# Compact results buffer for the first expert layer: separate send and gather addresses in route0, with a smaller y0 in experts0 and build

A Trainium2 kernel in raw Bass, reviewed for correctness before it was run.

## The reference

~~~python
import numpy as np
import jax
import jax.numpy as jnp
def _softmax(x, axis=-1):
    return jax.nn.softmax(x, axis=axis)
def _gelu(x):
    return jax.nn.gelu(x, approximate=True)
def _silu(x):
    return jax.nn.silu(x)
def _sigmoid(x):
    return jax.nn.sigmoid(x)
def _layernorm(x, axis=-1, eps=1e-05):
    m = jnp.mean(x, axis=axis, keepdims=True)
    v = jnp.var(x, axis=axis, keepdims=True)
    return (x - m) / jnp.sqrt(v + eps)
def _scatter_add(tgt, idx, src, axis=0):
    return tgt.at[idx].add(src)
def _segment_sum(src, seg, n):
    return jax.ops.segment_sum(src, seg, n)
kernel_name = 'mk_adj_ffn_d2_adj_r2_ecdef1'
def setup_inputs(seed: int=0):
    np.random.seed(seed)
    _w = jnp.asarray
    def _rec_inputs():
        import jax
        import jax.numpy as jnp
        _gk = jax.random.key(seed)
        x = -0.0002928 + 1 * jax.random.normal(jax.random.fold_in(_gk, 1), (4096, 256), jnp.float32)
        _a = jax.random.bernoulli(jax.random.fold_in(_gk, 2), 0.000488281, (4096, 4096))
        _a = jnp.logical_or(_a, jnp.swapaxes(_a, -1, -2))
        _a = jnp.logical_or(_a, jnp.eye(4096, dtype=bool))
        _af = _a.astype(jnp.float32)
        _af = _af * jax.random.uniform(jax.random.fold_in(_gk, 3), (4096, 4096), jnp.float32, 0.05, 1)
        adj = _af
        return (x, adj)
    x, adj = _rec_inputs()
    def _L0_gnn_setup():
        import jax, jax.numpy as jnp
        import numpy as np
        def _bin_sign(v):
            return jnp.sign(v)
        def _bin_sign_z(v):
            return jnp.maximum(jnp.sign(v), 0.0)
        key = jax.random.key(seed)
        k1, k2, k3 = jax.random.split(key, 3)
        N, D_IN, D_OUT = (4096, 256, 256)
        x = jax.random.normal(k1, (N, D_IN), dtype=jnp.float32)
        support = jax.random.uniform(k2, (N, N), dtype=jnp.float32)
        weight = jax.random.normal(k3, (D_OUT, D_IN), dtype=jnp.float32)
        return {'x': x, 'support': support, 'weight': weight}
    _L0_gnn_all = _L0_gnn_setup()
    _L0_gnn_in = {k: v for k, v in _L0_gnn_all.items() if k in ('weight',)}
    del _L0_gnn_all
    def _L0_ffn_setup():
        import jax, jax.numpy as jnp
        import numpy as np
        TOP_K = 6
        CAP_FACTOR = 2.0
        key = jax.random.key(seed)
        ks = jax.random.split(key, 9)
        B, S, D, F, E, SH = (4, 1024, 256, 128, 64, 2)
        return {'x': jax.random.normal(ks[0], (B, S, D), jnp.float32), 'router_w': jax.random.normal(ks[1], (E, D), jnp.float32) * 0.02, 'bias': jnp.zeros((E,), jnp.float32), 'shared_w_gate': jax.random.normal(ks[2], (SH, F, D), jnp.float32) * 0.02, 'shared_w_up': jax.random.normal(ks[3], (SH, F, D), jnp.float32) * 0.02, 'shared_w_down': jax.random.normal(ks[4], (SH, D, F), jnp.float32) * 0.02, 'w_gate': jax.random.normal(ks[5], (E, F, D), jnp.float32) * 0.02, 'w_up': jax.random.normal(ks[6], (E, F, D), jnp.float32) * 0.02, 'w_down': jax.random.normal(ks[7], (E, D, F), jnp.float32) * 0.02}
    _L0_ffn_all = _L0_ffn_setup()
    _L0_ffn_in = {k: v for k, v in _L0_ffn_all.items() if k in ('router_w', 'bias', 'shared_w_gate', 'shared_w_up', 'shared_w_down', 'w_gate', 'w_up', 'w_down')}
    del _L0_ffn_all
    def _L1_gnn_setup():
        import jax, jax.numpy as jnp
        import numpy as np
        IN_F = 256
        OUT_F = 256
        N = 4096
        key = jax.random.key(seed)
        k1, k2, k3 = jax.random.split(key, 3)
        x = jax.random.normal(k1, (N, IN_F), dtype=jnp.float32)
        graph = jax.random.uniform(k2, (N, N), dtype=jnp.float32)
        std = float(np.sqrt(2.0 / (IN_F + OUT_F)))
        weight = jax.random.normal(k3, (IN_F, OUT_F), dtype=jnp.float32) * std
        bias = jnp.zeros((OUT_F,), dtype=jnp.float32)
        return {'x': x, 'graph': graph, 'weight': weight, 'bias': bias}
    _L1_gnn_all = _L1_gnn_setup()
    _L1_gnn_in = {k: v for k, v in _L1_gnn_all.items() if k in ('weight', 'bias')}
    del _L1_gnn_all
    def _L1_ffn_setup():
        import jax, jax.numpy as jnp
        import numpy as np
        B, S, D, F, E, K = (64, 256, 256, 1024, 8, 2)
        key = jax.random.key(seed)
        k0, k1, k2, k3 = jax.random.split(key, 4)
        x = jax.random.normal(k0, (B, S, D), dtype=jnp.float32)
        Wr = jax.random.normal(k1, (D, E), dtype=jnp.float32) * D ** (-0.5)
        br = jnp.zeros((E,), dtype=jnp.float32)
        W1 = jax.random.normal(k2, (E, D, F), dtype=jnp.float32) * D ** (-0.5)
        b1 = jnp.zeros((E, F), dtype=jnp.float32)
        W2 = jax.random.normal(k3, (E, F, D), dtype=jnp.float32) * F ** (-0.5)
        b2 = jnp.zeros((E, D), dtype=jnp.float32)
        return {'x': x, 'Wr': Wr, 'br': br, 'W1': W1, 'b1': b1, 'W2': W2, 'b2': b2}
    _L1_ffn_all = _L1_ffn_setup()
    _L1_ffn_in = {k: v for k, v in _L1_ffn_all.items() if k in ('Wr', 'br', 'W1', 'b1', 'W2', 'b2')}
    del _L1_ffn_all
    return {'x': x, 'adj': adj, 'L0_gnn_weight': _L0_gnn_in['weight'], 'L0_ffn_router_w': _L0_ffn_in['router_w'], 'L0_ffn_bias': _L0_ffn_in['bias'], 'L0_ffn_shared_w_gate': _L0_ffn_in['shared_w_gate'], 'L0_ffn_shared_w_up': _L0_ffn_in['shared_w_up'], 'L0_ffn_shared_w_down': _L0_ffn_in['shared_w_down'], 'L0_ffn_w_gate': _L0_ffn_in['w_gate'], 'L0_ffn_w_up': _L0_ffn_in['w_up'], 'L0_ffn_w_down': _L0_ffn_in['w_down'], 'L1_gnn_weight': _L1_gnn_in['weight'], 'L1_gnn_bias': _L1_gnn_in['bias'], 'L1_ffn_Wr': _L1_ffn_in['Wr'], 'L1_ffn_br': _L1_ffn_in['br'], 'L1_ffn_W1': _L1_ffn_in['W1'], 'L1_ffn_b1': _L1_ffn_in['b1'], 'L1_ffn_W2': _L1_ffn_in['W2'], 'L1_ffn_b2': _L1_ffn_in['b2']}
def reference(x, adj, L0_gnn_weight, L0_ffn_router_w, L0_ffn_bias, L0_ffn_shared_w_gate, L0_ffn_shared_w_up, L0_ffn_shared_w_down, L0_ffn_w_gate, L0_ffn_w_up, L0_ffn_w_down, L1_gnn_weight, L1_gnn_bias, L1_ffn_Wr, L1_ffn_br, L1_ffn_W1, L1_ffn_b1, L1_ffn_W2, L1_ffn_b2):
    import jax
    import jax.numpy as jnp
    def _L0_gnn_ref(x, support, weight):
        import jax, jax.numpy as jnp
        import numpy as np
        def _bin_sign(v):
            return jnp.sign(v)
        def _bin_sign_z(v):
            return jnp.maximum(jnp.sign(v), 0.0)
        bw = _bin_sign(weight)
        ba = _bin_sign_z(x)
        xw = ba @ bw.T
        out = support @ xw
        return jax.nn.relu(out)
    def _L0_ffn_ref(x, router_w, bias, shared_w_gate, shared_w_up, shared_w_down, w_gate, w_up, w_down):
        import jax, jax.numpy as jnp
        import numpy as np
        TOP_K = 6
        CAP_FACTOR = 2.0
        B, S, D = x.shape
        E = router_w.shape[0]
        K = TOP_K
        N = B * S
        C = max(1, int(N * K * CAP_FACTOR / E))
        router_logits = jnp.einsum('bsd,ed->bse', x, router_w) + bias
        hg = jnp.einsum('bsd,efd->bsef', x, shared_w_gate)
        hu = jnp.einsum('bsd,efd->bsef', x, shared_w_up)
        shared_out = jnp.einsum('bsef,edf->bsd', jax.nn.silu(hg) * hu, shared_w_down)
        shared_out = shared_out / shared_w_gate.shape[0]
        router_probs = jax.nn.softmax(router_logits, axis=-1)
        topk_p, topk_i = jax.lax.top_k(router_probs, K)
        topk_p = topk_p / (jnp.sum(topk_p, axis=-1, keepdims=True) + 1e-09)
        x_flat = x.reshape(N, D)
        flat_e = topk_i.reshape(-1)
        flat_g = topk_p.reshape(-1)
        token_ids = jnp.repeat(jnp.arange(N), K)
        order = jnp.argsort(flat_e)
        se = flat_e[order]
        st = token_ids[order]
        sg = flat_g[order]
        M = se.shape[0]
        pos = jnp.arange(M)
        is_first = jnp.concatenate([jnp.ones((1,), bool), se[1:] != se[:-1]])
        group_starts = jax.lax.cummax(pos * is_first.astype(pos.dtype))
        slot = pos - group_starts
        valid = slot < C
        safe_slot = jnp.where(valid, slot, C)
        expert_in = jnp.zeros((E, C + 1, D), x.dtype).at[se, safe_slot].set(x_flat[st])
        expert_gate = jnp.zeros((E, C + 1), x.dtype).at[se, safe_slot].set(sg)
        expert_tok = jnp.full((E, C + 1), N, jnp.int32).at[se, safe_slot].set(st.astype(jnp.int32))
        expert_mask = jnp.zeros((E, C + 1), bool).at[se, safe_slot].set(valid)
        expert_in = expert_in[:, :C]
        expert_gate = expert_gate[:, :C]
        expert_tok = expert_tok[:, :C]
        expert_mask = expert_mask[:, :C]
        hg = jnp.einsum('ecd,efd->ecf', expert_in, w_gate)
        hu = jnp.einsum('ecd,efd->ecf', expert_in, w_up)
        expert_out = jnp.einsum('ecf,edf->ecd', jax.nn.silu(hg) * hu, w_down)
        fm = expert_mask.reshape(-1)
        dst = jnp.where(fm, expert_tok.reshape(-1), N)
        fg = jnp.where(fm, expert_gate.reshape(-1), jnp.zeros((), x.dtype))
        sparse = jax.ops.segment_sum(fg[:, None] * expert_out.reshape(-1, D), dst, num_segments=N + 1)[:N]
        return shared_out + sparse.reshape(B, S, D)
    def _L1_gnn_ref(x, graph, weight, bias):
        import jax, jax.numpy as jnp
        import numpy as np
        IN_F = 256
        OUT_F = 256
        N = 4096
        gt = graph.T
        deg = jnp.sum(gt, axis=1)
        d_inv_sqrt = deg ** (-0.5)
        norm = d_inv_sqrt[:, None] * gt * d_inv_sqrt[None, :]
        h = x @ weight
        y = norm @ h + bias
        return y
    def _L1_ffn_ref(x, Wr, br, W1, b1, W2, b2):
        import jax, jax.numpy as jnp
        import numpy as np
        B, S, D, F, E, K = (64, 256, 256, 1024, 8, 2)
        orig_shape = x.shape
        t = x.reshape(-1, orig_shape[-1])
        logits = t @ Wr + br
        gates = jax.nn.softmax(logits, axis=-1)
        top_vals, top_idx = jax.lax.top_k(gates, K)
        top_vals = top_vals / top_vals.sum(axis=-1, keepdims=True)
        onehot = jax.nn.one_hot(top_idx, E, dtype=t.dtype)
        combine = jnp.einsum('tk,tke->te', top_vals, onehot)
        out = jnp.zeros_like(t)
        for e in range(E):
            h = jax.nn.relu(t @ W1[e] + b1[e])
            y = h @ W2[e] + b2[e]
            out = out + combine[:, e:e + 1] * y
        return out.reshape(orig_shape)
    x = x + _L0_gnn_ref(_layernorm(x, axis=-1), adj, L0_gnn_weight)
    x = x + _L0_ffn_ref(_layernorm(x, axis=-1)[None], L0_ffn_router_w, L0_ffn_bias, L0_ffn_shared_w_gate, L0_ffn_shared_w_up, L0_ffn_shared_w_down, L0_ffn_w_gate, L0_ffn_w_up, L0_ffn_w_down)[0]
    x = x + _L1_gnn_ref(_layernorm(x, axis=-1), adj, L1_gnn_weight, L1_gnn_bias)
    x = x + _L1_ffn_ref(_layernorm(x, axis=-1)[None], L1_ffn_Wr, L1_ffn_br, L1_ffn_W1, L1_ffn_b1, L1_ffn_W2, L1_ffn_b2)[0]
    return x
_drawn_inputs = setup_inputs
def setup_inputs(seed=0):
    import zlib
    import numpy as np
    out = dict(_drawn_inputs(seed))
    spreads = {'L0_ffn_bias': (0.0, 0.8),
     'L1_gnn_bias': (0.0, 0.8),
     'L1_ffn_br': (0.0, 0.8),
     'L1_ffn_b1': (0.0, 2.0),
     'L1_ffn_b2': (0.0, 0.8)}
    factors = {'L0_ffn_router_w': 8.0,
     'L0_ffn_shared_w_gate': 8.0,
     'L0_ffn_shared_w_up': 8.0,
     'L0_ffn_shared_w_down': 8.0,
     'L0_ffn_w_gate': 8.0,
     'L0_ffn_w_up': 8.0,
     'L0_ffn_w_down': 8.0}
    for name, (base, spread) in spreads.items():
        noise = np.random.default_rng([zlib.crc32(name.encode()), seed]).standard_normal(out[name].shape)
        drawn = base * np.exp(spread * noise) if base else spread * noise
        out[name] = jnp.asarray(drawn.astype(out[name].dtype))
    for name, factor in factors.items():
        out[name] = (out[name] * factor).astype(out[name].dtype)
    return out
~~~

## The kernel before

This version passed the check below.

Parts that the change does not touch are left out, as marked.

~~~python
from contextlib import ExitStack
import numpy as np
import concourse.bass as bass
from concourse import mybir
F32 = mybir.dt.float32
F32R = mybir.dt.float32r
BF16 = mybir.dt.bfloat16
I32 = mybir.dt.int32
U32 = mybir.dt.uint32
ACT = mybir.ActivationFunctionType
ALU = mybir.AluOpType
AX = mybir.AxisListType
ds = bass.ds
P = 128
N, D = 4096, 256
NT = N // P
DC = D // P
EPS = 1e-5
E0, F0, K0 = 64, 128, 6
CAP = N * K0 * 2 // E0
RPP = CAP // P
HALF = CAP // 2
SPAN = CAP + HALF
SLOTS0 = E0 * SPAN
SKIP = 1 << 17
E1, F1, K1 = 8, 1024, 2
FB1 = F1 // P
T1 = 256
NT1 = N * K1 // T1 + E1
SLOTS1 = NT1 * T1
QW = 1024
NQ = N // QW
JS = 2
STEPS = NT // JS
RAW = 4
GR = STEPS // RAW
GT = QW // P
class Kernel:
    def __init__(self, nc, ctx):
        self.nc, self.ctx = nc, ctx
    def sem(self, name):
        return self.ctx.enter_context(self.nc.semaphore(name))
def wait_apart(eng, sem, value, passed):
    if not (isinstance(value, int) and value <= 0):
        eng.wait_ge(sem, value)
        eng.sem_inc(passed, 1)
def wait_from(eng, sem, value):
    if not (isinstance(value, int) and value <= 0):
        eng.wait_ge(sem, value)
def passes(eng, count):
    yield 0
    with eng.Fori(1, count) as it:
        yield it
def make_constants(k):
    nc, c = k.nc, k.ctx
    sb = lambda n, s, d: c.enter_context(nc.sbuf_tensor(n, s, d))
# ... lines 57 to 66 left out
def sign_features(k, x_in, w_t, xs0, xs1, y0):
    nc = k.nc
    G = NT // GT
    with ExitStack() as c:
        sb = lambda n, s, d: c.enter_context(nc.sbuf_tensor(n, s, d))
        ps = lambda n, s, d: c.enter_context(nc.psum_tensor(n, s, d))
# ... lines 73 to 84 left out
        with nc.Block() as block:
# ... lines 86 to 107 left out
            def _(dve):
# ... lines 109 to 114 left out
                for g in passes(dve, G):
                    x = k.x[:, ds(g * GT, GT), :]
                    dve.tensor_reduce(total[:], x, AX.X, ALU.add).then_inc(summed, 1)
                    dve.wait_ge(summed, g + 1)
                    dve.tensor_scalar(mean[:], total[:], 1.0 / D, None, ALU.mult).then_inc(averaged, 1)
                    dve.wait_ge(averaged, g + 1)
                    wait_from(dve, turned, g)
# ... lines 122 to 147 left out
def gnn(k, name, graph, features, finish, sum_degrees, fill=None):
    nc = k.nc
    passes = [(f, part) for f in range(len(features)) for part in range(2) if f + part < 2]
    with ExitStack() as c:
        sb = lambda n, s, d: c.enter_context(nc.sbuf_tensor(f"{name}_{n}", s, d))
        ps = lambda n, s, d: c.enter_context(nc.psum_tensor(f"{name}_{n}", s, d))
# ... lines 154 to 167 left out
        with nc.Block() as block:
# ... lines 169 to 194 left out
            def _(dve):
# ... lines 196 to 223 left out
                if sum_degrees:
                    dve.wait_ge(summed, RAW + NQ * STEPS)
                    dve.wait_ge(halfway, NQ * STEPS)
                    dve.tensor_reduce(k.deg[:], sums[:], AX.X, ALU.add).then_inc(finished, 1)
            @block.tensor
            def _(pe):
# ... lines 230 to 272 left out
def spreads(k, name):
    nc = k.nc
    with ExitStack() as c:
        sb = lambda n, s, d: c.enter_context(nc.sbuf_tensor(f"{name}_{n}", s, d))
# ... lines 277 to 279 left out
        with nc.Block() as block:
            @block.vector
            def _(dve):
                for g in range(NQ):
                    dve.tensor_reduce(k.mean[:, g * GT:(g + 1) * GT], k.x[:, g * GT:(g + 1) * GT, :], AX.X, ALU.add).then_inc(summed, 1)
                dve.wait_ge(summed, NQ)
                dve.tensor_scalar(neg[:], k.mean[:], -1.0 / D, None, ALU.mult).then_inc(averaged, 1)
                dve.wait_ge(averaged, 1)
                dve.tensor_scalar(k.mean[:], neg[:], -1.0, None, ALU.mult).then_inc(averaged, 1)
                dve.wait_ge(squared, 4 + NT)
                dve.tensor_scalar(var[:], squares[:], 1.0 / D, EPS, ALU.mult, ALU.add).then_inc(scaled, 1)
            @block.scalar
            def _(act):
# ... lines 293 to 304 left out
def route0(k, router_t, bias, shared, xs0, y0):
    nc = k.nc
    GTR = 4
    TOK = GTR * P
    KG = K0 * GTR
    with ExitStack() as c:
        sb = lambda n, s, d: c.enter_context(nc.sbuf_tensor(f"p3_{n}", s, d))
        ps = lambda n, s, d: c.enter_context(nc.psum_tensor(f"p3_{n}", s, d))
# ... lines 313 to 315 left out
        wsh = sb("wsh", [P, 2, 3 * D], F32)
        zrow = sb("zrow", [P, RPP // 2 * D], F32)
        counted = sb("counted", [P, E0], F32)
        xn = sb("xn", [P, 2, GTR, D], F32)
        xt = sb("xt", [P, 2, DC, TOK], F32)
        logits = sb("logits", [P, NT, E0], F32)
        lg = sb("lg", [P, GTR, E0], F32)
        top = sb("top", [P, GTR, 8], F32)
        topi = sb("topi", [P, GTR, 8], U32)
        tops = sb("tops", [P, NT, K0], F32)
        idx = sb("idx", [P, K0, GTR], F32)
        onehot = sb("onehot", [P, K0, GTR, E0], F32)
        prod = sb("prod", [P, K0, GTR, E0], F32)
        mask = sb("mask", [P, GTR, E0], BF16)
        before = sb("before", [P, GTR + 1, E0], BF16)
        rank = sb("rank", [P, K0, GTR], F32)
        slot = sb("slot", [P, K0, GTR], F32)
        full = sb("full", [P, K0, GTR], F32)
        slot_i = sb("slot_i", [P, 2, K0, GTR], U32)
        sg = sb("sg", [P, 2, TOK], F32)
        hid = sb("hid", [P, 2, TOK], F32)
        es = sb("es", [P, NT, E0], F32)
        z = sb("z", [P, NT], F32)
        t_ps, lg_ps, rank_ps = ps("t_ps", [P, DC, TOK], F32), ps("lg_ps", [P, 512], F32), ps("rank_ps", [P, 512], F32)
        gate_ps, up_ps, down_ps = ps("gate_ps", [P, TOK], F32), ps("up_ps", [P, TOK], F32), ps("down_ps", [P, GTR, D], F32)
        lgv = lg_ps[:, 0:GTR * E0].rearrange("p (t e) -> p t e", e=E0)
        rkv = rank_ps[:, 0:GTR * E0].rearrange("p (t e) -> p t e", e=E0)
        w_loaded, zeroed, zero_out = sem("w_loaded"), sem("zeroed"), sem("zero_out")
        normed, turned, xt_out, logged, ranked, scored = sem("normed"), sem("turned"), sem("xt_out"), sem("logged"), sem("ranked"), sem("scored")
        gated, lifted, silu_out, hidden, lowered, shared_in = sem("gated"), sem("lifted"), sem("silu_out"), sem("hidden"), sem("lowered"), sem("shared_in")
        chain, maxed, masked, slotted, scattered = sem("chain"), sem("maxed"), sem("masked"), sem("slotted"), [sem("scattered0"), sem("scattered1")]
        shifted, exped, totals, rows_known = sem("shifted"), sem("exped"), sem("totals"), sem("rows_known")
        NG = NT // GTR
        LINKS = 9 + GTR
        MASKED = 5 + GTR
        with nc.Block() as block:
            @block.sync
            def _(sp):
                sp.dma_start(wr[:], router_t.rearrange("(c p) e -> p c e", p=P)).then_inc(w_loaded, 16)
                sp.dma_start(bias_sb[:], bias.rearrange("(a e) -> a e", a=1).to_broadcast([P, E0])).then_inc(w_loaded, 16)
                sp.dma_start(wsh[:], shared.rearrange("s p n -> p s n")).then_inc(w_loaded, 16)
                sp.wait_ge(zeroed, 1)
                sp.dma_start(y0[SLOTS0:SLOTS0 + P, :], zrow[:, 0:D]).then_inc(zero_out, 16)
                sp.wait_ge(rows_known, 1)
                with sp.Fori(0, E0) as e:
                    rows = sp.value_load(k.rows0[0:1, ds(e, 1)], min_val=0, max_val=CAP)
                    sp.dma_start(xs0[ds(e * SPAN + rows, HALF), :].rearrange("(p r) d -> p (r d)", p=P), zrow[:]).then_inc(zero_out, 16)
                sp.wait_ge(zero_out, 16 * (1 + E0))
            @block.vector
            def _(dve):
                dve.memset(zrow[:], 0.0).then_inc(zeroed, 1)
                dve.memset(before[:, GTR, :], 0.0).then_inc(zeroed, 1)
                dve.wait_ge(zeroed, 2)
                dve.wait_ge(w_loaded, 48)
                for it in passes(dve, NG // 2):
                    for s in range(2):
                        n = it * 2 + s
                        links = n * LINKS
                        count = 0
                        def link(ins):
                            nonlocal count
                            count += 1
                            ins.then_inc(chain, 1)
                            dve.wait_ge(chain, links + count)
                        wait_apart(dve, scattered[s], it * (16 * KG), k.passed)
                        for t in range(GTR):
                            tile = n * GTR + t
                            dve.tensor_scalar(xn[:, s, t, :], k.x[:, tile, :], k.mean[:, ds(tile, 1)], k.rstd[:, ds(tile, 1)],
                                              ALU.subtract, ALU.mult).then_inc(normed, 1)
                        dve.wait_ge(logged, n + 1)
                        link(dve.tensor_tensor(lg[:], lgv, bias_sb[:, None, :].to_broadcast([P, GTR, E0]), ALU.add))
                        dve.tensor_copy(logits[:, ds(n * GTR, GTR), :], lg[:]).then_inc(scored, 1)
                        for t in range(GTR):
                            m = dve.max(top[:, t, :], lg[:, t, :])
                            m.then_inc(maxed, 1)
                        wait_apart(dve, maxed, n * (2 * GTR) + GTR, k.passed)
                        for t in range(GTR):
                            dve.max_index(topi[:, t, :], top[:, t, :], lg[:, t, :]).then_inc(maxed, 1)
                        dve.tensor_copy(tops[:, ds(n * GTR, GTR), :], top[:, :, 0:K0]).then_inc(scored, 1)
                        dve.wait_ge(maxed, (n + 1) * (2 * GTR))
                        link(dve.tensor_copy(idx[:], topi[:, :, 0:K0].rearrange("p t k -> p k t")))
                        link(dve.tensor_tensor(onehot[:], k.iota[:, None, None, :].to_broadcast([P, K0, GTR, E0]),
                                               idx[:, :, :, None].to_broadcast([P, K0, GTR, E0]), ALU.is_equal))
                        with nc.allow_low_precision(reason="zeros and ones are exact"):
                            link(dve.tensor_reduce(mask[:], onehot[:].rearrange("p k t e -> p t e k"), AX.X, ALU.add))
                        link(dve.tensor_copy(before[:, 0, :], before[:, GTR, :]))
                        for t in range(GTR):
                            link(dve.tensor_tensor(before[:, t + 1, :], before[:, t, :], mask[:, t, :], ALU.add))
                        assert count == MASKED
                        dve.wait_ge(ranked, n + 1)
                        link(dve.tensor_tensor(prod[:], onehot[:], rkv[:, None, :, :].to_broadcast([P, K0, GTR, E0]), ALU.mult))
                        link(dve.tensor_reduce(rank[:], prod[:], AX.X, ALU.add))
                        dve.tensor_scalar(full[:], rank[:], float(CAP), float(SKIP), ALU.is_ge, ALU.mult).then_inc(chain, 1)
                        link(dve.scalar_tensor_tensor(out=slot[:], in0=idx[:], scalar=float(SPAN), in1=rank[:], op0=ALU.mult, op1=ALU.add))
                        assert count == LINKS - 1
                        dve.wait_ge(chain, links + LINKS)
                        dve.tensor_tensor(slot[:], slot[:], full[:], ALU.add).then_inc(slotted, 1)
                        dve.wait_ge(slotted, n * 3 + 1)
                        dve.tensor_copy(slot_i[:, s, :, :], slot[:]).then_inc(slotted, 1)
                        dve.tensor_scalar(k.slots0[:, ds(n * GTR, GTR), :].rearrange("p t k -> p k t"), slot[:], float(SLOTS0), None, ALU.min).then_inc(slotted, 1)
                        for h in range(2):
                            dve.wait_ge(silu_out, n * 2 + h + 1)
                            wait_from(dve, lowered, n)
                            dve.tensor_tensor(hid[:, h, :], sg[:, h, :], up_ps[:], ALU.mult).then_inc(hidden, 1)
                        dve.wait_ge(lowered, n + 1)
                        dve.scalar_tensor_tensor(out=k.x[:, ds(n * GTR, GTR), :], in0=down_ps[:], scalar=0.5, in1=k.x[:, ds(n * GTR, GTR), :],
                                                 op0=ALU.mult, op1=ALU.add).then_inc(shared_in, 1)
                link_n = NG * LINKS
                def link2(ins):
                    nonlocal link_n
                    link_n += 1
                    ins.then_inc(chain, 1)
                    dve.wait_ge(chain, link_n)
                dve.wait_ge(totals, 1)
                link2(dve.tensor_scalar(counted[:], rank_ps[:, 0:E0], float(CAP), None, ALU.min))
                dve.tensor_copy(k.rows0[:], counted[:]).then_inc(rows_known, 1)
                dve.wait_ge(scored, 2 * NG)
                first = tops[:, :, 0:1]
                link2(dve.tensor_tensor(logits[:], logits[:], first.to_broadcast([P, NT, E0]), ALU.subtract))
                dve.tensor_tensor(k.gates0[:], tops[:], first.to_broadcast([P, NT, K0]), ALU.subtract).then_inc(shifted, 1)
                dve.wait_ge(exped, 2)
                link2(dve.tensor_reduce(z[:], es[:], AX.X, ALU.add))
                link2(dve.reciprocal(z[:], z[:]))
                link2(dve.tensor_tensor(k.gates0[:], k.gates0[:], z[:, :, None].to_broadcast([P, NT, K0]), ALU.mult))
                link2(dve.tensor_reduce(z[:], k.gates0[:], AX.X, ALU.add))
                link2(dve.tensor_scalar(z[:], z[:], 1e-9, None, ALU.add))
                link2(dve.reciprocal(z[:], z[:]))
                link2(dve.tensor_tensor(k.gates0[:], k.gates0[:], z[:, :, None].to_broadcast([P, NT, K0]), ALU.mult))
            @block.scalar
            def _(act):
# ... lines 446 to 458 left out
            def _(pe):
                pe.wait_ge(w_loaded, 48)
                for it in passes(pe, NG // 2):
                    for s in range(2):
# ... lines 463 to 471 left out
                        for t in range(GTR):
                            for d in range(DC):
                                m = pe.matmul(lgv[:, t, :], xt[:, s, d, t * P:(t + 1) * P], wr[:, d, :],
                                              start=(t == 0 and d == 0), stop=(d == DC - 1), skip_group_check=True)
                        m.then_inc(logged, 1)
                        for h in range(2):
                            wait_from(pe, hidden, n * 2 + h)
                            for (out, at) in ((gate_ps, 0), (up_ps, DC * F0)):
                                for d in range(DC):
                                    m = pe.matmul(out[:], wsh[:, h, at + d * F0:at + (d + 1) * F0], xt[:, s, d, :],
                                                  start=(d == 0), stop=(d == DC - 1))
                            m.then_inc(gated, 1)
                            if h:
                                continue
                            pe.wait_ge(chain, n * LINKS + MASKED)
                            wait_from(pe, slotted, n * 3)
                            pe.matmul(rank_ps[:, 0:GTR * E0], k.tri[:], mask[:].rearrange("p t e -> p (t e)"), start=True, stop=False)
                            pe.matmul(rank_ps[:, 0:GTR * E0], k.onesb[:], before[:, 0:GTR, :].rearrange("p t e -> p (t e)"),
                                      start=False, stop=True).then_inc(ranked, 1)
                        pe.wait_ge(hidden, n * 2 + 2)
                        wait_from(pe, shared_in, n)
                        for t in range(GTR):
                            for h in range(2):
                                m = pe.matmul(down_ps[:, t, :], hid[:, h, t * P:(t + 1) * P], wsh[:, h, 2 * DC * F0:],
                                              start=(h == 0 and t % 2 == 0), stop=(h == 1), skip_group_check=True)
                        m.then_inc(lowered, 1)
                pe.wait_ge(slotted, NG * 3)
                pe.matmul(rank_ps[:, 0:E0], k.onesb[:], before[:, GTR, :], start=True, stop=True).then_inc(totals, 1)
            @block.gpsimd
            def _(pool):
                for it in passes(pool, NG // 2):
                    for s in range(2):
                        n = it * 2 + s
                        wait_apart(pool, slotted, (n + 1) * 3, k.passed)
                        for kk in range(K0):
                            for t in range(GTR):
                                pool.indirect_dma_start(xs0, bass.IndirectOffsetOnAxis(ap=slot_i[:, s, kk, t:t + 1], axis=0),
                                                        xn[:, s, t, :], None, bounds_check=SLOTS0 - 1, oob_is_err=False
                                                        ).then_inc(scattered[s], 16)
                for s in range(2):
                    pool.wait_ge(scattered[s], NG // 2 * KG * 16)
UN = 8
def units(eng, total):
    for j in range(UN):
        yield 0, j
    with eng.Fori(1, total // UN - 1) as it:
        for j in range(UN):
            yield it, j
    for j in range(UN):
# ... lines 521 to 529 left out
def experts0(k, weights, xs0, y0):
    nc = k.nc
    U = 2 * E0
    RH = RPP // 2
    WN = 3 * D
    XR = 4
    with ExitStack() as c:
        sb = lambda n, s, d: c.enter_context(nc.sbuf_tensor(f"p4_{n}", s, d))
        ps = lambda n, s, d: c.enter_context(nc.psum_tensor(f"p4_{n}", s, d))
        sem = lambda n: k.sem(f"p4_{n}")
        pair = lambda n, s: [sb(n + "_high", s, F32R), sb(n + "_low", s, F32R)]
        xe = sb("xe", [P, XR, 2, RH, D], F32)
        we = sb("we", [P, XR, WN], F32)
        w = pair("w", [P, 2, WN])
        xt = pair("xt", [P, 2, DC, HALF])
        sg = sb("sg", [P, 2, HALF], F32)
        hid = sb("hid", [P, 2, HALF], F32)
        hid_parts = pair("hid_parts", [P, 2, HALF])
        ye = sb("ye", [P, 4, RH, D], F32)
        t_ps = ps("t_ps", [P, DC, 512], F32)
        gate_ps, up_ps = ps("gate_ps", [P, 2, 512], F32), ps("up_ps", [P, 2, 512], F32)
        down_ps = ps("down_ps", [P, 4, D], F32)
        loaded = [sem(f"loaded{s}") for s in range(XR)]
        stored = [sem(f"stored{s}") for s in range(4)]
        turned, xt_high, xt_low, w_high, w_low, lifted, silu_out, hidden, hid_high, hid_low, lowered, y_out, cleared = [
            sem(n) for n in ("turned", "xt_high", "xt_low", "w_high", "w_low", "lifted", "silu_out", "hidden", "hid_high",
                             "hid_low", "lowered", "y_out", "cleared")]
        xs_v = xs0.rearrange("(e b p r) d -> e b p (r d)", b=SPAN // HALF, p=P, r=RH)
        y_v = y0[0:SLOTS0, :].rearrange("(e b p r) d -> e b p (r d)", b=SPAN // HALF, p=P, r=RH)
        def last(r, j):
            return isinstance(r, int) and at(r, j) == U - 1
        def is_first(r, j):
            return isinstance(r, int) and at(r, j) == 0
        with nc.Block() as block:
            @block.sync
            def _(sp):
                sp.wait_ge(cleared, 1)
                for it in passes(sp, E0 // XR):
                    for s in range(XR):
                        sp.wait_ge(lowered, it * (2 * XR) + (2 * s + 2))
                        e = it * XR + s
                        rows = sp.value_load(k.rows0[0:1, ds(e, 1)], min_val=0, max_val=CAP)
                        sp.dma_start(we[:, s, :], weights[ds(e, 1), :, :].rearrange("a p n -> p (a n)")).then_inc(loaded[s], 16)
                        sp.dma_start(xe[:, s, 0, :, :].rearrange("p r d -> p (r d)"),
                                     xs_v[ds(e, 1), 0, :, :].rearrange("a p n -> p (a n)")).then_inc(loaded[s], 16)
                        sp.dma_start(xe[:, s, 1, :, :].rearrange("p r d -> p (r d)"),
                                     xs_v[ds(e, 1), 1, :, :].rearrange("a p n -> p (a n)"),
                                     bounds_check="skip_entire_dma", cond=(rows > HALF)).then_inc(loaded[s], 16)
            @block.tensor
            def _(pe):
                pe.sem_inc(lowered, 2 * XR)
                def turn(r, j):
# ... lines 582 to 585 left out
                    wait_from(pe, xt_low, at(r, j))
                    for i in range(RH):
                        for d in range(DC):
                            m = pe.transpose(t_ps[:, d, i * P:(i + 1) * P], xe[:, e, j % 2, i, d * P:(d + 1) * P], k.ident[:])
# ... lines 590 to 617 left out
            def _(dve):
                dve.memset(xe[:], 0.0).then_inc(cleared, 1)
                def low_turned(r, j):
                    dve.wait_ge(xt_high, at(r, j) + 1)
                    dve.tensor_tensor(xt[1][:, j % 2, :, :], t_ps[:, :, 0:HALF], xt[0][:, j % 2, :, :].bitcast(F32), ALU.subtract).then_inc(xt_low, 1)
                def low_weights(r, j):
                    dve.wait_ge(w_high, r * (UN // 2) + j // 2 + 1)
# ... lines 625 to 627 left out
                for r, j in units(dve, U):
                    if not last(r, j):
                        low_turned(*moved(r, j, 1))
                    dve.wait_ge(silu_out, at(r, j) + 1)
                    dve.tensor_tensor(hid[:, j % 2, :], sg[:, j % 2, :], up_ps[:, j % 2, 0:HALF], ALU.mult).then_inc(hidden, 1)
                    if j % 2 == 1 and not last(r, j):
                        low_weights(*moved(r, j, 1))
# ... lines 635 to 637 left out
            def _(act):
                def high_turned(r, j):
                    act.wait_ge(turned, at(r, j) + 1)
                    act.activation(xt[0][:, j % 2, :, :], t_ps[:, :, 0:HALF], ACT.Copy).then_inc(xt_high, 1)
                def high_weights(r, j):
                    act.wait_ge(loaded[j // 2], r * 48 + 48)
                    act.wait_ge(lowered, at(r, j) + (2 * XR - 2))
                    act.activation(w[0][:, j // 2 % 2, :], we[:, j // 2, :], ACT.Copy).then_inc(w_high, 1)
                def take_lowered(r, j):
                    act.wait_ge(lowered, at(r, j) + (2 * XR + 1))
                    wait_from(act, stored[j % 4], (r * 2 + j // 4) * 16)
                    act.activation(ye[:, j % 4, :, :], down_ps[:, 0:RH, :], ACT.Copy).then_inc(y_out, 1)
                high_weights(0, 0)
                high_turned(0, 0)
                for r, j in units(act, U):
                    if not last(r, j):
                        high_turned(*moved(r, j, 1))
                    act.wait_ge(lifted, at(r, j) + 1)
                    act.activation(sg[:, j % 2, :], gate_ps[:, j % 2, 0:HALF], ACT.Silu).then_inc(silu_out, 1)
                    if not is_first(r, j):
                        take_lowered(*moved(r, j, -1))
# ... lines 659 to 664 left out
            def _(pool):
                for it in passes(pool, U // UN):
                    for j in range(UN):
                        wait_apart(pool, y_out, at(it, j) + 1, k.passed)
                        pool.dma_start(y_v[ds(it * (UN // 2) + j // 2, 1), j % 2, :, :].rearrange("a p n -> p (a n)"),
                                       ye[:, j % 4, :, :].rearrange("p r d -> p (r d)")).then_inc(stored[j % 4], 16)
                for s in range(4):
                    pool.wait_ge(stored[s], U // 4 * 16)
def combine(k, name, y, slots, gates, kn, bias=None, out=None):
    nc = k.nc
    R = 4
    with ExitStack() as c:
        sb = lambda n, s, d: c.enter_context(nc.sbuf_tensor(f"{name}_{n}", s, d))
# ... lines 678 to 682 left out
        with nc.Block() as block:
            @block.gpsimd
            def _(pool):
                for it in passes(pool, NT // R):
                    for s in range(R):
                        n = it * R + s
                        wait_apart(pool, added, n * kn + kn, k.passed)
                        pool.tensor_copy(at_i[:, s, :], slots[:, n, :]).then_inc(copied, 1)
                        wait_apart(pool, copied, n + 1, k.passed)
                        for i in range(kn):
                            pool.indirect_dma_start(rows[:, s, i, :], None, y, bass.IndirectOffsetOnAxis(ap=at_i[:, s, i:i + 1], axis=0)
                                                    ).then_inc(gathered[s], 16)
            @block.vector
            def _(dve):
                dve.sem_inc(added, R * kn)
                for it in passes(dve, NT // R):
                    for s in range(R):
                        n = it * R + s
                        dve.wait_ge(gathered[s], (it + 1) * (16 * kn))
                        for i in range(kn):
                            if i:
                                dve.wait_ge(added, n * kn + (R * kn + i))
                            dve.scalar_tensor_tensor(out=k.x[:, n, :], in0=rows[:, s, i, :], scalar=gates[:, n, i:i + 1], in1=k.x[:, n, :],
                                                     op0=ALU.mult, op1=ALU.add).then_inc(added, 1)
            @block.sync
            def _(sp):
# ... lines 709 to 713 left out
def project(k, weight, bias):
    nc = k.nc
    GTR = 4
    NG = NT // GTR
    with ExitStack() as c:
        sb = lambda n, s, d: c.enter_context(nc.sbuf_tensor(f"p5b_{n}", s, d))
        ps = lambda n, s, d: c.enter_context(nc.psum_tensor(f"p5b_{n}", s, d))
# ... lines 721 to 730 left out
        with nc.Block() as block:
# ... lines 732 to 739 left out
            def _(dve):
                dve.wait_ge(loaded, 32)
                dve.wait_ge(rooted, 1)
                for it in passes(dve, NG // 2):
                    for s in range(2):
                        n = it * 2 + s
                        wait_from(dve, turned, n)
                        for t in range(GTR):
                            tile = n * GTR + t
                            dve.tensor_scalar(xn[:, s, t, :], k.x[:, tile, :], k.mean[:, ds(tile, 1)], k.rstd[:, ds(tile, 1)],
                                              ALU.subtract, ALU.mult).then_inc(normed, 1)
                        dve.wait_ge(normed, (n + 1) * GTR)
                        dve.tensor_tensor(k.x[:, ds(n * GTR, GTR), :], k.x[:, ds(n * GTR, GTR), :],
                                          b[:, None, :].to_broadcast([P, GTR, D]), ALU.add).then_inc(biased, 1)
                        dve.wait_ge(made, n + 1)
                        dve.tensor_tensor(g32[:, s, :, :], h_ps[:, s, :, :], k.dinv[:, ds(n * GTR, GTR), None].to_broadcast([P, GTR, D]),
                                          ALU.mult).then_inc(scaled, 1)
                        dve.wait_ge(high, n + 1)
                        dve.tensor_tensor(k.g_low[:, ds(n * GTR, GTR), :], g32[:, s, :, :], k.g_high[:, ds(n * GTR, GTR), :].bitcast(F32),
                                          ALU.subtract).then_inc(low, 1)
            @block.scalar
            def _(act):
                for it in passes(act, NG // 2):
                    for s in range(2):
                        n = it * 2 + s
                        act.wait_ge(turned, n + 1)
                        act.activation(xt[:, s, :, :], t_ps[:, s, :, :], ACT.Copy).then_inc(xt_out, 1)
                        wait_apart(act, scaled, n + 1, k.passed)
                        act.activation(k.g_high[:, ds(n * GTR, GTR), :], g32[:, s, :, :], ACT.Copy).then_inc(high, 1)
            @block.tensor
# ... lines 770 to 785 left out
def route1(k, router, bias, xs1):
    nc = k.nc
    GTR = 4
    NG = NT // GTR
    with ExitStack() as c:
        sb = lambda n, s, d: c.enter_context(nc.sbuf_tensor(f"p7_{n}", s, d))
        ps = lambda n, s, d: c.enter_context(nc.psum_tensor(f"p7_{n}", s, d))
# ... lines 793 to 822 left out
        with nc.Block() as block:
            MASKED = 2 * NT + 1 + K1 + 5 + 1 + 2 * 5
# ... lines 825 to 838 left out
            def _(pe):
                pe.wait_ge(loaded, 32)
                for it in passes(pe, NG // 2):
                    for s in range(2):
# ... lines 843 to 853 left out
                        m.then_inc(logged, 1)
                pe.wait_ge(chain, MASKED)
                flat = lambda a: a.rearrange("p t e -> p (t e)")
                pe.matmul(rank_ps[:, 0:NT * E1], k.tri[:], flat(mask[:]), start=True, stop=False)
# ... lines 858 to 860 left out
            def _(dve):
                dve.wait_ge(loaded, 32)
                for it in passes(dve, NG // 2):
                    for s in range(2):
                        n = it * 2 + s
                        wait_from(dve, turned, n)
                        for t in range(GTR):
                            tile = n * GTR + t
                            dve.tensor_scalar(k.xring[:, s, t, :], k.x[:, tile, :], k.mean[:, ds(tile, 1)], k.rstd[:, ds(tile, 1)],
                                              ALU.subtract, ALU.mult).then_inc(normed, 1)
                        dve.wait_ge(normed, (n + 1) * GTR)
                        dve.tensor_copy(xn[:, ds(n * GTR, GTR), :], k.xring[:, s, :, :]).then_inc(scored, 1)
                        dve.wait_ge(logged, n + 1)
                        dve.tensor_tensor(logits[:, ds(n * GTR, GTR), :], lg_ps[:, s, 0:GTR * E1].rearrange("p (t e) -> p t e", e=E1),
                                          bias_sb[:, None, :].to_broadcast([P, GTR, E1]), ALU.add).then_inc(scored, 1)
                dve.wait_ge(scored, 2 * NG)
                links = 0
                def link(*steps):
                    nonlocal links
                    for step in steps:
                        step.then_inc(chain, 1)
                    links += len(steps)
                    dve.wait_ge(chain, links)
                link(*[dve.max(top[:, t, :], logits[:, t, :]) for t in range(NT)])
                link(*[dve.max_index(topi[:, t, :], top[:, t, :], logits[:, t, :]) for t in range(NT)])
# ... lines 886 to 914 left out
                link(dve.tensor_copy(k.owner1[:], owner[:]), dve.tensor_reduce(slot[:].rearrange("p t k -> p k t"), prod[:], AX.X, ALU.add))
                dve.tensor_copy(k.slots1[:], slot[:]).then_inc(placed, 1)
                dve.tensor_tensor(k.gates1[:], top[:, :, 0:K1], top[:, :, 0:1].to_broadcast([P, NT, K1]), ALU.subtract).then_inc(shifted, 1)
                dve.wait_ge(exped, 1)
# ... lines 919 to 930 left out
def experts1(k, weights, b1, b2, xs1, y1):
    nc = k.nc
    R = 2
    TR = T1 // P
    WN = DC * F1 + FB1 * D
    with ExitStack() as c:
        sb = lambda n, s, d: c.enter_context(nc.sbuf_tensor(f"p8_{n}", s, d))
        ps = lambda n, s, d: c.enter_context(nc.psum_tensor(f"p8_{n}", s, d))
# ... lines 939 to 950 left out
        with nc.Block() as block:
# ... lines 952 to 996 left out
            def _(dve):
                dve.sem_inc(y_out, R)
                for it in passes(dve, NT1 // R):
                    for s in range(R):
                        n = it * R + s
                        dve.wait_ge(turned, n + 1)
                        dve.tensor_copy(xt[:, s, :, :], t_ps[:]).then_inc(xt_out, 1)
                        dve.wait_ge(lowered, n + 1)
                        wait_from(dve, stored[s], it * 16)
                        dve.tensor_tensor(y[:, s, :, :], down_ps[:, s, :, :], bias2[:, s, None, :].to_broadcast([P, TR, D]), ALU.add).then_inc(y_out, 1)
            @block.gpsimd
            def _(pool):
                for it in passes(pool, NT1 // R):
                    for s in range(R):
                        wait_apart(pool, y_out, it * R + (R + s + 1), k.passed)
                        pool.dma_start(y_v[ds(it * R + s, 1), :, :].rearrange("a p n -> p (a n)"), y[:, s, :, :].rearrange("p r d -> p (r d)")).then_inc(stored[s], 16)
                for s in range(R):
                    pool.wait_ge(stored[s], NT1 // R * 16)
def build(nc, a, out, stop=99):
    xs0 = nc.dram_tensor("sent0", [SLOTS0, D], F32).ap()
    y0 = nc.dram_tensor("results0", [SLOTS0 + P, D], F32).ap()
    xs1 = nc.dram_tensor("sent1", [SLOTS1, D], F32).ap()
    y1 = nc.dram_tensor("results1", [SLOTS1, D], F32).ap()
    with ExitStack() as ctx:
        k = Kernel(nc, ctx)
        make_constants(k)
        sb = lambda c, n, s, d: c.enter_context(nc.sbuf_tensor(n, s, d))
        k.mean, k.rstd = sb(ctx, "mean", [P, NT], F32), sb(ctx, "rstd", [P, NT], F32)
        with ExitStack() as c:
            k.xw = sb(c, "xw", [P, NT, D], F32R)
            sign_features(k, a["x"], a["gnn0_t"], xs0, xs1, y0)
            def add_rows(dve, q, rows, finished):
                x = k.x[:, q * GT:(q + 1) * GT, :]
                dve.tensor_tensor(x, x, rows, ALU.add).then_inc(finished, 1)
            gnn(k, "p2", a["adj_t"], [k.xw], add_rows, True, fill=None)
        with ExitStack() as c:
            k.rows0 = sb(c, "rows0", [P, E0], I32)
            k.slots0, k.gates0 = sb(c, "slots0", [P, NT, K0], U32), sb(c, "gates0", [P, NT, K0], F32)
            spreads(k, "p3a")
            route0(k, a["router0_t"], a["bias0"], a["shared0"], xs0, y0)
            experts0(k, a["experts0"], xs0, y0)
            combine(k, "p5", y0, k.slots0, k.gates0, K0)
        with ExitStack() as c:
            k.g_high, k.g_low = sb(c, "g_high", [P, NT, D], F32R), sb(c, "g_low", [P, NT, D], F32R)
            spreads(k, "p5a")
            project(k, a["gnn1"], a["gnn1_bias"])
            def add_scaled(dve, q, rows, finished):
                for t in range(GT):
                    tile = q * GT + t
                    m = dve.scalar_tensor_tensor(out=k.x[:, tile, :], in0=rows[:, t, :], scalar=k.dinv[:, tile:tile + 1], in1=k.x[:, tile, :],
                                                 op0=ALU.mult, op1=ALU.add)
                m.then_inc(finished, 1)
            gnn(k, "p6", a["adj"], [k.g_high, k.g_low], add_scaled, False, fill=[xs1])
# ... lines 1050 to 1056 left out
def kernel(**inputs):
# ... lines 1058 to 1084 left out
    aps = {n[3:]: nc.dram_tensor(n, v.shape, mybir.dt.from_np(v.dtype), kind="ExternalInput").ap() for n, v in arrays.items()}
    out = nc.dram_tensor("out", (N, D), F32, kind="ExternalOutput").ap()
# ... lines 1087 to 1090 left out
~~~

## The change

The send buffer xs0 needs SPAN rows per expert because of its zero margin, but the results buffer y0 only needs CAP. The change gives y0 its own dense layout of RESULTS0 = E0 * CAP rows plus P zero rows. In route0 the overflow penalty is folded into `rank` once, and two addresses are derived from it: `slot` with stride SPAN for the scatter and `where` with stride CAP for the later gather. The chain and `slotted` counts are adjusted to the new instruction sequence.

~~~diff
--- before.py
+++ after.py
@@ -21,8 +21,9 @@
 RPP = CAP // P
 HALF = CAP // 2
 SPAN = CAP + HALF
 SLOTS0 = E0 * SPAN
+RESULTS0 = E0 * CAP
 SKIP = 1 << 17
 E1, F1, K1 = 8, 1024, 2
 FB1 = F1 // P
 T1 = 256
@@ -330,8 +331,9 @@
         before = sb("before", [P, GTR + 1, E0], BF16)
         rank = sb("rank", [P, K0, GTR], F32)
         slot = sb("slot", [P, K0, GTR], F32)
         full = sb("full", [P, K0, GTR], F32)
+        where = sb("where", [P, K0, GTR], F32)
         slot_i = sb("slot_i", [P, 2, K0, GTR], U32)
         sg = sb("sg", [P, 2, TOK], F32)
         hid = sb("hid", [P, 2, TOK], F32)
         es = sb("es", [P, NT, E0], F32)
@@ -345,18 +347,18 @@
         gated, lifted, silu_out, hidden, lowered, shared_in = sem("gated"), sem("lifted"), sem("silu_out"), sem("hidden"), sem("lowered"), sem("shared_in")
         chain, maxed, masked, slotted, scattered = sem("chain"), sem("maxed"), sem("masked"), sem("slotted"), [sem("scattered0"), sem("scattered1")]
         shifted, exped, totals, rows_known = sem("shifted"), sem("exped"), sem("totals"), sem("rows_known")
         NG = NT // GTR
-        LINKS = 9 + GTR
+        LINKS = 11 + GTR
         MASKED = 5 + GTR
         with nc.Block() as block:
             @block.sync
             def _(sp):
                 sp.dma_start(wr[:], router_t.rearrange("(c p) e -> p c e", p=P)).then_inc(w_loaded, 16)
                 sp.dma_start(bias_sb[:], bias.rearrange("(a e) -> a e", a=1).to_broadcast([P, E0])).then_inc(w_loaded, 16)
                 sp.dma_start(wsh[:], shared.rearrange("s p n -> p s n")).then_inc(w_loaded, 16)
                 sp.wait_ge(zeroed, 1)
-                sp.dma_start(y0[SLOTS0:SLOTS0 + P, :], zrow[:, 0:D]).then_inc(zero_out, 16)
+                sp.dma_start(y0[RESULTS0:RESULTS0 + P, :], zrow[:, 0:D]).then_inc(zero_out, 16)
                 sp.wait_ge(rows_known, 1)
                 with sp.Fori(0, E0) as e:
                     rows = sp.value_load(k.rows0[0:1, ds(e, 1)], min_val=0, max_val=CAP)
                     sp.dma_start(xs0[ds(e * SPAN + rows, HALF), :].rearrange("(p r) d -> p (r d)", p=P), zrow[:]).then_inc(zero_out, 16)
@@ -405,15 +407,16 @@
                         dve.wait_ge(ranked, n + 1)
                         link(dve.tensor_tensor(prod[:], onehot[:], rkv[:, None, :, :].to_broadcast([P, K0, GTR, E0]), ALU.mult))
                         link(dve.tensor_reduce(rank[:], prod[:], AX.X, ALU.add))
                         dve.tensor_scalar(full[:], rank[:], float(CAP), float(SKIP), ALU.is_ge, ALU.mult).then_inc(chain, 1)
-                        link(dve.scalar_tensor_tensor(out=slot[:], in0=idx[:], scalar=float(SPAN), in1=rank[:], op0=ALU.mult, op1=ALU.add))
-                        assert count == LINKS - 1
-                        dve.wait_ge(chain, links + LINKS)
-                        dve.tensor_tensor(slot[:], slot[:], full[:], ALU.add).then_inc(slotted, 1)
-                        dve.wait_ge(slotted, n * 3 + 1)
+                        count += 1
+                        link(dve.tensor_tensor(rank[:], rank[:], full[:], ALU.add))
+                        dve.scalar_tensor_tensor(out=slot[:], in0=idx[:], scalar=float(SPAN), in1=rank[:], op0=ALU.mult, op1=ALU.add).then_inc(chain, 1)
+                        count += 1
+                        link(dve.scalar_tensor_tensor(out=where[:], in0=idx[:], scalar=float(CAP), in1=rank[:], op0=ALU.mult, op1=ALU.add))
+                        assert count == LINKS
                         dve.tensor_copy(slot_i[:, s, :, :], slot[:]).then_inc(slotted, 1)
-                        dve.tensor_scalar(k.slots0[:, ds(n * GTR, GTR), :].rearrange("p t k -> p k t"), slot[:], float(SLOTS0), None, ALU.min).then_inc(slotted, 1)
+                        dve.tensor_scalar(k.slots0[:, ds(n * GTR, GTR), :].rearrange("p t k -> p k t"), where[:], float(RESULTS0), None, ALU.min).then_inc(slotted, 1)
                         for h in range(2):
                             dve.wait_ge(silu_out, n * 2 + h + 1)
                             wait_from(dve, lowered, n)
                             dve.tensor_tensor(hid[:, h, :], sg[:, h, :], up_ps[:], ALU.mult).then_inc(hidden, 1)
@@ -483,9 +486,9 @@
                             m.then_inc(gated, 1)
                             if h:
                                 continue
                             pe.wait_ge(chain, n * LINKS + MASKED)
-                            wait_from(pe, slotted, n * 3)
+                            wait_from(pe, slotted, n * 2)
                             pe.matmul(rank_ps[:, 0:GTR * E0], k.tri[:], mask[:].rearrange("p t e -> p (t e)"), start=True, stop=False)
                             pe.matmul(rank_ps[:, 0:GTR * E0], k.onesb[:], before[:, 0:GTR, :].rearrange("p t e -> p (t e)"),
                                       start=False, stop=True).then_inc(ranked, 1)
                         pe.wait_ge(hidden, n * 2 + 2)
@@ -494,16 +497,16 @@
                             for h in range(2):
                                 m = pe.matmul(down_ps[:, t, :], hid[:, h, t * P:(t + 1) * P], wsh[:, h, 2 * DC * F0:],
                                               start=(h == 0 and t % 2 == 0), stop=(h == 1), skip_group_check=True)
                         m.then_inc(lowered, 1)
-                pe.wait_ge(slotted, NG * 3)
+                pe.wait_ge(slotted, NG * 2)
                 pe.matmul(rank_ps[:, 0:E0], k.onesb[:], before[:, GTR, :], start=True, stop=True).then_inc(totals, 1)
             @block.gpsimd
             def _(pool):
                 for it in passes(pool, NG // 2):
                     for s in range(2):
                         n = it * 2 + s
-                        wait_apart(pool, slotted, (n + 1) * 3, k.passed)
+                        wait_apart(pool, slotted, (n + 1) * 2, k.passed)
                         for kk in range(K0):
                             for t in range(GTR):
                                 pool.indirect_dma_start(xs0, bass.IndirectOffsetOnAxis(ap=slot_i[:, s, kk, t:t + 1], axis=0),
                                                         xn[:, s, t, :], None, bounds_check=SLOTS0 - 1, oob_is_err=False
@@ -554,9 +557,9 @@
         turned, xt_high, xt_low, w_high, w_low, lifted, silu_out, hidden, hid_high, hid_low, lowered, y_out, cleared = [
             sem(n) for n in ("turned", "xt_high", "xt_low", "w_high", "w_low", "lifted", "silu_out", "hidden", "hid_high",
                              "hid_low", "lowered", "y_out", "cleared")]
         xs_v = xs0.rearrange("(e b p r) d -> e b p (r d)", b=SPAN // HALF, p=P, r=RH)
-        y_v = y0[0:SLOTS0, :].rearrange("(e b p r) d -> e b p (r d)", b=SPAN // HALF, p=P, r=RH)
+        y_v = y0[0:RESULTS0, :].rearrange("(e b p r) d -> e b p (r d)", b=2, p=P, r=RH)
         def last(r, j):
             return isinstance(r, int) and at(r, j) == U - 1
         def is_first(r, j):
             return isinstance(r, int) and at(r, j) == 0
@@ -1013,9 +1016,9 @@
                 for s in range(R):
                     pool.wait_ge(stored[s], NT1 // R * 16)
 def build(nc, a, out, stop=99):
     xs0 = nc.dram_tensor("sent0", [SLOTS0, D], F32).ap()
-    y0 = nc.dram_tensor("results0", [SLOTS0 + P, D], F32).ap()
+    y0 = nc.dram_tensor("results0", [RESULTS0 + P, D], F32).ap()
     xs1 = nc.dram_tensor("sent1", [SLOTS1, D], F32).ap()
     y1 = nc.dram_tensor("results1", [SLOTS1, D], F32).ap()
     with ExitStack() as ctx:
         k = Kernel(nc, ctx)
~~~

## The check

The check is the build for the chip, then a run in the instruction-level simulator with its race detector on. The run must end, and the outputs must be finite and agree with the reference within bounds. The ways it can end:

A. it passes
B. a data race: two accesses to the same memory (SBUF, PSUM or DRAM) that nothing orders, a PSUM bank conflict among them
C. a semaphore race: a wait that different increments can meet, or an increment or clear that is not ordered with a wait and can change what the wait sees
D. deadlock or hang: instructions wait on each other for ever, whether the build finds the cycle, the simulator stops, or the run times out
E. NaN or inf turns up in an output or on the way
F. wrong values: finite, but they differ from the reference by more than the check allows
G. a read of memory that was never written or still holds another tile's data, or an access out of bounds
H. the build refuses the kernel: no space, an operand or instruction that the hardware rules do not allow, or a check of the builder such as low-precision accumulation
I. the chip stops the program with an error

## The review, before the run

**Least trusted: the VectorE sequence after `ranked`.** The order of issue is now:

1. `link(dve.tensor_reduce(rank[:], prod[:], ...))`, which ends with a wait, so `rank` is settled.
2. `dve.tensor_scalar(full[:], rank[:], ...).then_inc(chain, 1)`, followed only by the Python line `count += 1`.
3. `link(dve.tensor_tensor(rank[:], rank[:], full[:], ALU.add))`.

`link` receives an instruction that has already been issued. It attaches the increment and emits the wait after that instruction. Between steps 2 and 3 the engine therefore sees no wait at all, yet step 3 reads the `full` that step 2 writes. It also overwrites the `rank` that step 2 reads.

With numbers for n = 0: `rank`'s link waits for chain >= 11, `full` raises it to 12, and the add raises it to 13. The next wait is for 13, after the add. No instruction waits for 12 before `full` is consumed.

In the old order, the instruction after `full` was the `slot` product, which does not read `full`. `dve.wait_ge(chain, links + LINKS)` then stood before `slot + full`. The change moved the consumer up to the producer's heels and dropped that wait.

The Trainium skill, "VectorE: DVE Perf Modes", says the pipeline drain does not make a same-engine read-after-write safe, and that a semaphore is needed. The tiles here hold 24 elements per partition, short enough to lie wholly inside the stale tail it reports. The rest of the kernel follows that rule: `spreads` waits on `averaged` between dependent operations, and `combine` waits on `added` between updates of `k.x`. A race detector should report `full`, on the first trip.

**Second unlinked pair.** `slot` and `where` both read `idx` and the new `rank`, after the wait for 13. They do not depend on each other. The link after `where` waits for 15, which covers both. Safe.

**Chain counts.** Nine links come before MASKED = 5 + 4 = 9. Then come prod 10, rank 11, full 12, add 13, slot 14 and where 15. LINKS = 11 + 4 = 15 and `assert count == LINKS` holds. PE waits for `n * LINKS + MASKED`, and `link_n = NG * LINKS` = 120 matches. Safe.

**`slotted`.** There are two increments per trip now, from the `slot_i` and `k.slots0` writes. PE waits for `n * 2`, then `NG * 2` = 16 at the end. The pool waits for `(n + 1) * 2`. All three were updated. Safe.

**Reuse of `slot` and `where` next trip.** The readers raise `slotted`, PE waits for `n * 2` before `ranked`, and VectorE waits for `ranked` before rewriting. Safe.

**`slot_i` and `xn` reuse.** This is still guarded by `wait_apart(dve, scattered[s], ...)`. Safe.

**Addresses.** CAP = 768, SPAN = 1152, SLOTS0 = 73728, RESULTS0 = 49152, SKIP = 131072. A full slot gives at least 131072 in both forms. The scatter bound SLOTS0 - 1 drops it, and the `min` sends the gather to row 49152, which `y0[RESULTS0:RESULTS0 + P, :]` zeroes. Otherwise `where` is at most 63 * 768 + 767 = 49151. All values are below 2^24 and exact in fp32.

**`y_v`.** 49152 / (2 * 128 * 3) = 64 experts, and `j % 2` indexes b = 2. Every result row is written, so the gather reads no unwritten rows. `xs_v` keeps b = 3, matching the scatter.

**Space.** `where` costs 96 bytes per partition and y0 shrinks. Safe. `sign_features` still takes y0, with its body not shown; a SLOTS0-sized use there would break, but that is unlikely.

**Numerics.** If the engine behaved in order, the values would equal the old ones.

Chances: A 8%, B 84%, C 2%, D 1%, E 1%, F 2%, G 1%, H 1%, I 0%.

Forecast: B

## The result

The version failed with a data race.

~~~text
RaceCondition: Single-core race (core 0)
READ(p3_full) without proper synchronization with prior op WRITE(p3_full) which is DVE instruction #126, but this READ is only synchronized with DVE instructions through #125.
Prior Instruction I-2380 : DVE TensorScalarPtr wait:S[p3_chain]>=11 out=[dt.float32@p3_full_set:[[24, 128], [1, 24]]] in=[dt.float32@p3_rank_set:[[24, 128], [1, 24]], 768, 131072] op0=AluOpType.is_ge reverse0=False op1=AluOpType.mult reverse1=False apply_transpose=False is_tensor_scalar_addr=False is_scalar_tensor_tensor=False is_tensor_tensor_scan=False negate_second_output=False  update:S[p3_chain]++1
Current Instruction I-2381 : DVE TensorTensor out=[dt.float32@p3_rank_set:[[24, 128], [1, 24]]] in=[dt.float32@p3_rank_set:[[24, 128], [1, 24]], dt.float32@p3_full_set:[[24, 128], [1, 24]]] op=AluOpType.add  update:S[p3_chain]++1
~~~

## The repair

A later version passed the same check. Against the failing version:

~~~diff
--- before.py
+++ after.py
@@ -401,20 +401,19 @@
                         with nc.allow_low_precision(reason="zeros and ones are exact"):
                             link(dve.tensor_reduce(mask[:], onehot[:].rearrange("p k t e -> p t e k"), AX.X, ALU.add))
                         link(dve.tensor_copy(before[:, 0, :], before[:, GTR, :]))
                         for t in range(GTR):
                             link(dve.tensor_tensor(before[:, t + 1, :], before[:, t, :], mask[:, t, :], ALU.add))
                         assert count == MASKED
                         dve.wait_ge(ranked, n + 1)
                         link(dve.tensor_tensor(prod[:], onehot[:], rkv[:, None, :, :].to_broadcast([P, K0, GTR, E0]), ALU.mult))
                         link(dve.tensor_reduce(rank[:], prod[:], AX.X, ALU.add))
-                        dve.tensor_scalar(full[:], rank[:], float(CAP), float(SKIP), ALU.is_ge, ALU.mult).then_inc(chain, 1)
-                        count += 1
+                        link(dve.tensor_scalar(full[:], rank[:], float(CAP), float(SKIP), ALU.is_ge, ALU.mult))
                         link(dve.tensor_tensor(rank[:], rank[:], full[:], ALU.add))
                         dve.scalar_tensor_tensor(out=slot[:], in0=idx[:], scalar=float(SPAN), in1=rank[:], op0=ALU.mult, op1=ALU.add).then_inc(chain, 1)
                         count += 1
                         link(dve.scalar_tensor_tensor(out=where[:], in0=idx[:], scalar=float(CAP), in1=rank[:], op0=ALU.mult, op1=ALU.add))
                         assert count == LINKS
                         dve.tensor_copy(slot_i[:, s, :, :], slot[:]).then_inc(slotted, 1)
                         dve.tensor_scalar(k.slots0[:, ds(n * GTR, GTR), :].rearrange("p t k -> p k t"), where[:], float(RESULTS0), None, ALU.min).then_inc(slotted, 1)
                         for h in range(2):
                             dve.wait_ge(silu_out, n * 2 + h + 1)
~~~

## Why

**The fault.** Three lines of the new sequence in `route0` matter:

`dve.tensor_scalar(full[:], rank[:], float(CAP), float(SKIP), ALU.is_ge, ALU.mult).then_inc(chain, 1)`
`count += 1`
`link(dve.tensor_tensor(rank[:], rank[:], full[:], ALU.add))`

The first issues the write of `full`. The second is Python bookkeeping and emits nothing. In the third, the add is issued while the argument of `link` is being built. Only then does `link` attach the increment and emit `dve.wait_ge(chain, links + count)`, so that wait stands behind the add. Nothing stands between the write of `full` and the read of `full`.

**How the message comes about.** On the first trip `n` is 0 and `links` is 0. Nine increments bring `count` to MASKED. The product is the tenth and the reduction into `rank` the eleventh, and its `link` waits for 11. That wait appears on the prior instruction as `wait:S[p3_chain]>=11`, which fixes the trip as `n = 0`, since `n = 1` would show 26.

Writing `full` raises `chain` to 12 and the add raises it to 13. The current instruction carries an update but no wait. VectorE's last wait before it covers work up to the reduction, so the READ is "only synchronized with DVE instructions through #125", while the write of `full` is #126.

**Why the earlier version passed.** There too `full` was issued with a bare `then_inc`. The next instruction, the `slot` product, does not read `full`. Then `dve.wait_ge(chain, links + LINKS)` waited for 13 with LINKS = 13, which covers both `full` and `slot`, before `slot + full`. The change made the reader of `full` the very next instruction and removed that wait.

**The repair.** It replaces the bare instruction and the `count += 1` with `link(dve.tensor_scalar(full[:], ...))`. On the first trip VectorE now waits for `chain >= 12` before the add is issued. The number of increments is unchanged: `link` adds one to `count` itself, so the total is still 15, `assert count == LINKS` still holds, and the tensor engine's `n * LINKS + MASKED` needs no change. This is a real ordering of the reader behind the writer's completion, so it cures the fault and does not merely silence the check.

The same wait also orders the add's overwrite of `rank` behind the read of `rank` by the `full` instruction. The message names only the read of `full`. Whether the detector would have objected to the overwrite alone is not settled.

**What has nothing to do with it.** The repair leaves alone RESULTS0, the `where` tile, the new `y_v`, the two-per-trip `slotted` counts and the smaller `y0`, and the later version passes with all of them. The remaining bare pair, `slot` followed by `count += 1` and `link(... where ...)`, also stays. Neither instruction reads the other's output, and the wait for 15 stands before `slot_i` and `k.slots0` are written from them.

## On a chip

It could do harm on a chip: the add may read an old `full`, so an entry beyond capacity could miss its penalty or a valid one could receive it, giving wrong addresses and wrong values without an error. This rests on the Trainium skill's "VectorE: DVE Perf Modes", which states that the pipeline drain does not protect a same-engine read-after-write and reports stale reads measured on trn2. No run of this kernel on a chip is shown, and this exact pair of instructions is not among the measured cases.

## The review in hindsight

The review named the cause and chose the right letter. The deciding step was to place the wait that `link` emits: it "attaches the increment and emits the wait after that instruction". Counting `chain` as 11, 12, 13 then showed that no instruction waits for 12 before `full` is consumed. It also named the tile and the trip that the tool later reported, and separated this pair from the harmless `slot` and `where` pair.

One supporting remark goes further than its source. The phrase "short enough to lie wholly inside the stale tail it reports" applies a figure measured with a `tensor_copy` and bf16 columns to an fp32 add of 24 elements. The forecast did not need it, since the missing wait is enough for the detector.

## What to carry to other kernels

When a change reorders a chain of operations on one engine, check each new neighbouring pair for a read of what the instruction before has just written, since program order on VectorE does not make that read safe. For a helper that takes an issued instruction, note on which side of it the wait falls: the wait of `link` stands after its own argument, so it never holds that argument back, and it covers that argument only while `count` matches the increments issued. Correct totals and a passing count assertion show only that the increments add up. For a bare `then_inc`, check that a wait covering that increment stands before the first reader of what the instruction wrote.
